# A change to a kernel

A Trainium2 kernel in raw Bass. Each change is traced through the code before it is run; then its result is given, and at the end why.

## The inputs

The reference program's inputs, by name, type and shape:

~~~text
L0_attn_hidden_states: float32 [4, 512, 1024]
L0_attn_W_in: float32 [4096, 1024]
L0_attn_conv_w: float32 [2048, 4]
L0_attn_conv_b: float32 [2048]
L0_attn_Wx: float32 [96, 2048]
L0_attn_dt_ln_w: float32 [64]
L0_attn_b_ln_w: float32 [16]
L0_attn_c_ln_w: float32 [16]
L0_attn_Wdt: float32 [2048, 64]
L0_attn_dt_bias: float32 [2048]
L0_attn_A: float32 [2048, 16]
L0_attn_D_param: float32 [2048]
L0_attn_W_out: float32 [1024, 2048]
L0_ffn_W: float32 [1024, 1024]
L0_ffn_b: float32 [1024]
L0_ffn_A: float32 [64, 1024]
L0_ffn_B: float32 [1024, 64]
L0_ffn_gate_w: float32 [4, 1024]
L0_ffn_gate_b: float32 [4]
~~~

## The kernel

This version passes the check below. Parts that the changes do not touch are left out, as marked.

~~~python
from contextlib import ExitStack
import concourse.bass as bass
from concourse import mybir
F32 = mybir.dt.float32
F32R = mybir.dt.float32r
ALU = mybir.AluOpType
ACT = mybir.ActivationFunctionType
AX = mybir.AxisListType
P = 128
MIXER_EPS = 1e-6
LN_EPS = 1e-5
LORA_RANKS = (8, 16, 32, 64)
SOFTPLUS_CAP = 30.0
NSEQ, T, H, D, N, R = 4, 512, 1024, 2048, 16, 64
TT, HT, DT = T // P, H // P, D // P
GT = 4
NG = DT // GT
S = R + 2 * N
KC = 4
NR = len(LORA_RANKS)
WK = 4
IN_HEAD = range(DT)
def low_of(b, k):
    return ("x_low" if b else "x_first", (b, k))
UNITS = [(b, g, n) for b in range(NSEQ) for g in range(NG) for n in range(N)]
PER_SEQ = NG * N
BANKS, SCRATCH, RAW, SPLIT = 3, 4, 4, 4
DECAYS, TURNED, DRIVES = 3, 2, 3
ADDED = TT - 1
GATES_BEFORE = (4, 16, 8, 4)
TURN_FIRST, ADD_FIRST = 30, 4
ENGINES = ("PE", "DVE", "ACT", "POOL", "SP")
class Once:
    def __init__(self, engine):
        self.engine, self.reached = engine, {}
    def wait_ge(self, semaphore, value):
        if self.reached.get(id(semaphore), 0) < value:
            self.engine.wait_ge(semaphore, value)
            self.reached[id(semaphore)] = value
class Plan:
    DELAY = {"PE": 0.25, "DVE": 0.13, "ACT": 0.13, "POOL": 0.15, "SP": 2.0}
    def __init__(self):
        self.pieces, self.work = {}, {e: [] for e in ENGINES}
        self.count, self.total = {}, {}
        self.pools = {"bank": BANKS, "scratch": SCRATCH, "raw": RAW, "split": SPLIT}
        self.place, self.before, self.prior = {}, {}, {}
        self.weights = []
    def put(self, engine, due, us, stage, key, needs=(), take=(), give=(), spare=0, kb=0):
        assert (stage, key) not in self.pieces, (stage, key)
        self.pieces[stage, key] = dict(engine=engine, due=due, us=us, name=(stage, key), needs=list(needs), take=list(take),
                                       give=list(give), spare=spare, kb=kb, order=len(self.pieces))
    def arrange(self):
        def e_of(name):
            return self.pieces[name]["engine"]
# ... lines 55 to 116 left out
def make_plan():
    plan = Plan()
    put = plan.put
    uses = {}
    def raw_weight(what, due, last, kb=256):
        n = uses[what] = uses.get(what, 0) + 1
        w = (what, n)
        plan.weights.append(dict(kind="raw", what=what, free=last, key=w))
        put("SP", due, 0.35, "raw_load", ("raw", w), take=[("raw", w)], kb=kb)
        return w
# ... lines 127 to 139 left out
    def split_product(stage, key, tile, due, needs, scratch):
        source, s = (lambda k: ("x1_low", (key[0], k))) if stage == "f_mm" else (lambda k: low_of(key[0], k)), key[0]
        for k in range(HT):
            if k % WK == 0:
                w, there = split_weight((tile, k // WK), due + k * 0.3, (stage, (*key, k + WK - 1)))
            put("PE", due + k * 0.3, 0.69, stage, (*key, k), [there, source(k), *(needs if k == 0 else [(stage, (*key, k - 1))])],
                take=[("bank", (stage, key))] if k == 0 else scratch if k == HT - 1 else [],
                give=[("split", w)] if k % WK == WK - 1 else [], spare=1 if k == 0 else 0)
    def products(b):
        return [(stage, (b, j, HT - 1)) for stage in ("u_mm", "g_mm") for j in range(DT)]
    def u_job(b, j, due):
        key = (b, j)
        split_product("u_mm", key, j, due, [], [("scratch", ("u", key))])
        put("ACT", due + 3, 0.69, "u_tap", key, [("u_mm", (b, j, HT - 1)), ("taps", 0)])
        put("DVE", due + 3.5, 2.18, "u_conv", key, [("u_tap", key)])
        put("ACT", due + 4, 0.53, "u_tanh", key, [("u_conv", key)])
        put("DVE", due + 4.5, 0.585, "u_silu", key, [("u_tanh", key)] + ([("o_mm", (b - 2, h, DT - 1)) for h in range(HT)] if b > 1 else []),
            give=[("bank", ("u_mm", key)), ("scratch", ("u", key))])
        return 8 * 0.69
    def g_job(b, j, due):
        key = (b, j)
        split_product("g_mm", key, DT + j, due, [], [("scratch", ("g", key))])
        put("ACT", due + 3, 0.5, "g_tanh", key, [("g_mm", (b, j, HT - 1))])
        put("DVE", due + 3.5, 0.57, "g_silu", key, [("g_tanh", key)], give=[("bank", ("g_mm", key))])
        put("SP", due + 4, 0.35, "g_store", key, [("g_silu", key)], give=[("scratch", ("g", key))], kb=256)
        return 8 * 0.69
    def ssm_job(b, due):
        whole = [("u_silu", (b, j)) for j in range(DT)]
        ws = [raw_weight(("w_x", i), due - 6, ("ssm_mm", (b, TT - 1)), 192) for i in range(DT // WK)]
        for tt in range(TT):
            put("PE", due + tt * 0.1, 3.6, "ssm_mm", (b, tt), whole + [("raw_load", ("raw", w)) for w in ws] if tt == 0 else
                [("ssm_mm", (b, tt - 1))], take=[("bank", ("ssm_mm", b))] if tt == 0 else [],
                give=[("raw", w) for w in ws] if tt == TT - 1 else [])
        put("ACT", due + 0.4, 0.5, "ssm_copy", b, [("ssm_mm", (b, TT - 1))] + ([("ssm_turn_b", b - 1)] if b else []) + (
            [("route_mask", b - 2)] if b > 1 else []), give=[("bank", ("ssm_mm", b))])
        put("DVE", due + 0.5, 3.0, "ssm_stat", b, [("ssm_copy", b)] + ([("ssm_turn_dt", b - 1)] if b else []) + (
            [("route_turn", b - 2)] if b > 1 else []))
        put("ACT", due + 0.6, 2.8, "ssm_sqrt", b, [("ssm_stat", b)])
        put("DVE", due + 0.7, 4.5, "ssm_norm", b, [("ssm_sqrt", b)])
        put("PE", due + 0.8, 0.45, "ssm_turn_dt", b, [("ssm_norm", b)], take=[("bank", ("ssm_turn_dt", b))])
        put("PE", due + 0.8, 0.45, "ssm_turn_b", b, [("ssm_norm", b)],
            take=[("bank", ("ssm_turn_b", b)), ("scratch", ("b_cols", b))])
        put("ACT", due + 0.9, 0.67, "dt_cols", b, [("ssm_turn_dt", b)] + ([("delta_mm", (b - 1, NG - 1, t)) for t in range(GT)] if b else []),
            give=[("bank", ("ssm_turn_dt", b))])
        put("ACT", due + 1.0, 0.67, "b_cols", b, [("ssm_turn_b", b)], give=[("bank", ("ssm_turn_b", b))])
        put("SP", due + 1, 0.35, "b_store", b, [("b_cols", b)], give=[("scratch", ("b_cols", b))], kb=32)
        return TT * 3.6 + 1.0
    def delta_job(b, g, half, due):
        tiles, old = (2 * half, 2 * half + 1), []
        if (b, g) >= (0, 2):
            b0, g0 = (b, g - 2) if g >= 2 else (b - 1, g + 2)
            old = [("decay", (UNITS.index((b0, g0, N - 1)), t)) for t in tiles] + [("du", (b0, g0))]
        beside = [("scan", (UNITS.index((b, g - 1, 4 * half + 1)), 0))] if g else []
        for t in tiles:
            key = (b, g, t)
            put("PE", due, 1.0, "delta_mm", key, [("dt_cols", b), *old, *beside, *[("delta_mm", (b, g, t - 1))] * (t % 2)],
                take=[("bank", ("delta_mm", (b, g, x))) for x in tiles] if t % 2 == 0 else [])
            put("DVE", due + 0.6, 0.645, "d_min", key, [("delta_mm", key), *old])
        put("ACT", due + 0.9, 2.3, "d_exp", (b, g, half), [("d_min", (b, g, t)) for t in tiles])
        put("ACT", due + 0.9, 2.6, "d_ln", (b, g, half), [("d_exp", (b, g, half))])
        for t in tiles:
            put("DVE", due + 1.2, 0.655, "d_max", (b, g, t), [("d_ln", (b, g, half))], give=[("bank", ("delta_mm", (b, g, t)))])
    def y_job(b, g, t, due):
        key, last = (b, g, t), UNITS.index((b, g, N - 1))
        put("SP", due - 3, 0.35, "g_load", key, [("g_store", (b, g * GT + t)), ("drive", last)],
            take=[("scratch", ("y", key))], spare=1, kb=256)
        put("PE", due, 0.45, "y_turn", key, [("add", (last, tt)) for tt in range(ADDED)] + [("sum", last)],
            take=[("bank", ("y_turn", key))])
        put("DVE", due + 0.3, 0.655, "y_skip", key, [("y_turn", key), ("du", (b, g))], give=[("bank", ("y_turn", key))])
        put("POOL", due + 2, 1.23, "y_gate", key, [("g_load", key), ("y_skip", key)], give=[("scratch", ("y", key))])
    def turn_back(name, s, h, due, needs):
        key = (s, h)
        product = ("bank", (name + "_mm", key))
        put("ACT", due, 0.56, name + "_copy", key, needs, give=[product])
        put("PE", due + 1, 0.45, name + "_turn", key, [(name + "_copy", key)], take=[("bank", (name + "_turn", key))],
            give=[("scratch", (name, key))])
        put("DVE", due + 1.5, 0.585, name + "_add", key, [(name + "_turn", key), ("rows_load", s)] + (
            [("x1_turn", (s, i)) for i in range(HT)] if name == "f" else []), give=[("bank", (name + "_turn", key))])
        return 0.45
    def out_job(s, h, due):
        key = (s, h)
        for k in range(DT):
            last = ("o_mm", (s, h, k | (WK - 1)))
            if k % WK == 0:
                w = raw_weight(("w_out", h, k // WK), due + 0.4 * k - 4, last)
            put("PE", due + 0.4 * k, 0.86, "o_mm", (s, h, k), [("raw_load", ("raw", w))] + (
                [("o_mm", (s, h, k - 1))] if k else [("y_gate", (s, j // GT, j % GT)) for j in range(DT)]),
                take=[("bank", ("o_mm", key))] if k == 0 else [("scratch", ("o", key))] if k == DT - 1 else [],
                give=[("raw", w)] if k % WK == WK - 1 else [], spare=1 if k == 0 else 0)
        return DT * 0.86 + turn_back("o", s, h, due + 6.5, [("o_mm", (s, h, DT - 1))])
    def ffn_job(s, h, due):
        split_product("f_mm", (s, h), 2 * DT + h, due, [("route_mm", (s, TT - 1))], [])
        put("PE", due + 3, 0.53, "f_lora", (s, h), [("lora_cols", s), ("f_mm", (s, h, HT - 1))], take=[("scratch", ("f", (s, h)))])
        return 8 * 0.69 + 0.53 + turn_back("f", s, h, due + 3.5, [("f_lora", (s, h))])
    def norm(name, s, due):
        added = [("o_add" if name == "ln1" else "f_add", (s, h)) for h in range(HT)]
        for i in range(TT):
            put("DVE", due + 0.1 * i, 1.4, name + "_stats", (s, i), added)
        put("DVE", due + 0.5, 0.3, name + "_var", s, [(name + "_stats", (s, i)) for i in range(TT)] + (
            [("ln1_norm", (s, TT - 1))] if name == "ln2" else [("ln2_norm", (s - 1, TT - 1))] if s else []))
        put("ACT", due + 0.6, 2.8, name + "_sqrt", s, [(name + "_var", s)])
        put("DVE", due + 0.7, 0.5, name + "_shift", s, [(name + "_sqrt", s)])
        for i in range(TT):
            put("ACT", due + 0.8 + 0.1 * i, 1.1, name + "_norm", (s, i), [(name + "_shift", s)])
    def x1_job(s, h, due):
        key = (s, h)
        old = products(s + 1) if s + 1 < NSEQ else [("f_mm", (s - 1, i, HT - 1)) for i in range(HT)]
        put("PE", due, 0.45, "x1_turn", key, [("ln1_norm", (s, TT - 1)), *old], take=[("bank", ("x1_turn", key))])
        put("ACT", due + 0.3, 0.59, "x1_high", key, [("x1_turn", key), *old])
        put("DVE", due + 0.6, 0.585, "x1_low", key, [("x1_high", key)], give=[("bank", ("x1_turn", key))])
        return 0.45
    def route_job(s, due):
        ws = [raw_weight(("route", i), due - 5, ("route_mm", (s, TT - 1)), 136) for i in range(HT // WK)]
        for tt in range(TT):
# ... lines 254 to 268 left out
    def beside(b):
        s, jobs = b - 1, []
        if 0 <= b < NSEQ:
            first = max(GATES_BEFORE[b], 8)
            jobs += [(5.5, lambda due, j=j: g_job(b, j, due)) for j in range(GATES_BEFORE[b], first)]
        if s >= 0:
            jobs += [(14.2, lambda due, h=h: out_job(s, h, due)) for h in range(HT)]
        if 0 <= b < NSEQ:
            jobs += [(5.5, lambda due, j=j: g_job(b, j, due)) for j in range(first, DT)]
        if s >= 0:
            jobs += [(4.0, lambda due: norm("ln1", s, due))]
            jobs += [(0.9, lambda due, h=h: x1_job(s, h, due)) for h in range(HT)]
            jobs += [(16.5, lambda due: route_job(s, due))]
            jobs += [(6.5, lambda due, h=h: ffn_job(s, h, due)) for h in range(HT)]
            jobs += [(0.0, lambda due: norm("ln2", s, due + 6))]
        if b + 1 < NSEQ:
            if b >= 0:
                jobs += [(4.0, lambda due: load_x(b + 1, due))]
            gates = GATES_BEFORE[b + 1] if b >= 0 else 0
            for j in range(DT):
                jobs += [(5.5, lambda due, j=j: u_job(b + 1, j, due))]
                jobs += [(5.5, lambda due, i=i: g_job(b + 1, i, due)) for i in range(j * gates // DT, (j + 1) * gates // DT)]
            jobs += [(20.0, lambda due: ssm_job(b + 1, due))]
            jobs += [(2.0, lambda due, half=half: delta_job(b + 1, 0, half, due)) for half in range(2)]
            jobs += [(5.5, lambda due, j=j: g_job(b + 1, j, due)) for j in range(gates, GATES_BEFORE[b + 1])]
        total, at = sum(cost for cost, _ in jobs), 0.0
        start, steps = (-150, 140) if b < 0 else (4 * PER_SEQ * b, 4 * PER_SEQ - 60)
        for cost, job in jobs:
            job(start + steps * at / total)
            at += cost
    def load_x(b, due):
        old = [("f_mm", (b - 2, h, HT - 1)) for h in range(HT)] if b > 1 else products(0) if b else []
        for k in range(HT):
            put("SP", due - 4 + 0.1 * k, 0.35, "raw_load", ("x", (b, k)), take=[("raw", (b, k))], kb=256)
            put("ACT", due + 0.1 * k, 0.62, "x_high", (b, k), [("raw_load", ("x", (b, k))), *old])
            put("POOL" if b else "DVE", due + 0.1 * k, 1.28 if b else 0.69, *low_of(b, k), [("x_high", (b, k))], give=[("raw", (b, k))])
    load_x(0, -200)
    put("SP", -185, 1.5, "consts", 0)
    put("DVE", -180, 0.5, "taps", 0, [("consts", 0)])
    put("SP", -20, 0.35, "rows_load", 0, kb=2048)
    for b in range(-1, NSEQ + 1):
        beside(b)
    for s in range(NSEQ):
        due = 4 * PER_SEQ * (s + 2) - 40
        put("SP", due, 0.35, "rows_store", s, [("ln2_norm", (s, TT - 1))], kb=2048)
        if s + 1 < NSEQ:
            put("SP", due + 1, 0.35, "rows_load", s + 1, [("rows_store", s)], kb=2048)
    for s, (b, g, n) in enumerate(UNITS):
        q = 4 * s
        put("SP", q - 10, 0.35, "fetch", s, [("b_store", b)] + ([("drive", s - 2)] if s > 1 else []), kb=256)
        if n == 0:
            put("POOL", q - 8.5, 4.95, "du", (b, g), [("d_max", (b, g, t)) for t in range(GT)] +
                [("u_silu", (b, g * GT + t)) for t in range(GT)] + ([("drive", s - 1)] if s else []))
# ... lines 322 to 332 left out
        for tt in range(TT):
# ... lines 334 to 344 left out
def build_mixer_ffn(nc, ins, out):
    x_rows, x_cols = ins["x_rows"], ins["x_cols"]
    plan = make_plan()
    place, before, count = plan.place, plan.before, plan.count
    with ExitStack() as ctx:
        def sbuf(name, shape, dtype=F32):
            return ctx.enter_context(nc.sbuf_tensor(name, shape, dtype))
        def psum(name, shape):
            return ctx.enter_context(nc.psum_tensor(name, shape, F32))
        def sem(name):
            return ctx.enter_context(nc.semaphore(name))
        b_rows_dram = nc.dram_tensor("b_rows", [NSEQ, N, T], F32, kind="Internal").ap()
        split_dram = nc.dram_tensor("w_split", [2 * DT + HT, HT // WK, P, 2, WK * P], F32, kind="Internal").ap()
        gates_dram = nc.dram_tensor("gates", [NSEQ, DT, P, T], F32, kind="Internal").ap()
        rows = sbuf("rows", [P, TT, H])
        cols_high = sbuf("cols_high", [P, HT, T], F32R)
        cols_low = sbuf("cols_low", [P, HT, T], F32R)
        raw = [sbuf(f"w_raw{i}", [P, WK * P]) for i in range(RAW)]
        split = [sbuf(f"w_split{i}", [P, 2, WK * P], F32R) for i in range(SPLIT)]
        chan = [sbuf(f"channels{i}", [P, DT, T]) for i in range(2)]
# ... lines 365 to 369 left out
        scratch = [sbuf(f"scratch{i}", [P, T]) for i in range(SCRATCH)]
# ... lines 371 to 398 left out
        banks = [psum(f"bank{i}", [P, T]) for i in range(BANKS)]
        state_banks = [psum(f"state_t{i}", [P, GT * P]) for i in range(TURNED)]
        decay = [psum(f"decay{i}", [P, T]) for i in range(DECAYS)]
        DMAS = ("raw_load", "w_load", "w_store", "g_store", "g_load", "rows_load", "rows_store", "b_store", "fetch", "consts")
        signal = {stage: sem(f"{stage}_done") for stage in plan.total if stage not in DMAS}
        raw_loaded = [sem(f"raw_loaded{i}") for i in range(RAW)]
        split_loaded = [sem(f"split_loaded{i}") for i in range(SPLIT)]
        split_stored = [sem(f"split_stored{i}") for i in range(SPLIT)]
        gate_stored = [sem(f"gate_stored{i}") for i in range(SCRATCH)]
        gate_loaded = [sem(f"gate_loaded{i}") for i in range(SCRATCH)]
        b_loaded = [sem(f"b_loaded{i}") for i in range(2)]
        rows_loaded, b_stored, out_stored, const_loaded = (
            sem("rows_loaded"), sem("b_stored"), sem("out_stored"), sem("const_loaded"))
        identity_zeroed, identity_made = sem("identity_zeroed"), sem("identity_made")
        vector_chain = sem("vector_chain")
        landed, stores, raised = {}, {}, {}
        for _, stage, key in plan.work["SP"]:
            if stage == "consts":
                continue
# ... lines 418 to 424 left out
                to, by = gate_stored[place["scratch", ("g", key)]], 16
            elif stage == "g_load":
                to, by = gate_loaded[place["scratch", ("y", key)]], 16
            elif stage == "fetch":
                to, by = b_loaded[key % 2], 16
            else:
                to, by = {"rows_load": rows_loaded, "b_store": b_stored, "rows_store": out_stored}[stage], 16
            raised[id(to)] = raised.get(id(to), 0) + by
            landed[stage, key] = (to, raised[id(to)])
        def read(s, tt):
            return done("add", (s, tt)) if tt < ADDED else done("scale", s)
        def done(stage, key):
            return landed[stage, key] if (stage, key) in landed else (signal[stage], count[stage, key])
# ... lines 438 to 443 left out
        CONSTS = 16 * len(consts)
# ... lines 445 to 451 left out
        def k_tiles(slot, cols=P):
            return slot[:, 0:WK * cols].rearrange("p (k m) -> p k m", k=WK)
        block = ctx.enter_context(nc.Block())
        @block.sync
        def _(engine):
            e = Once(engine)
            def load_consts():
                for dst, src in consts:
                    engine.dma_start(dst, src).then_inc(const_loaded, 16)
            for _, stage, key in plan.work["SP"]:
                if stage == "consts":
                    load_consts()
                elif stage == "raw_load":
# ... lines 465 to 478 left out
                        engine.dma_start(k_tiles(slot), ins["w_out"][h][:, i * WK:(i + 1) * WK, :]).then_inc(arrived, 16)
# ... lines 480 to 482 left out
                    else:
                        i = what[0][1]
                        both = k_tiles(slot, R + NR)
                        engine.dma_start(both[:, :, 0:R], ins["lora_a"][:, i * WK:(i + 1) * WK, :]).then_inc(arrived, 16)
                        engine.dma_start(both[:, :, R:R + NR], ins["gate_w"][:, i * WK:(i + 1) * WK, :]).then_inc(arrived, 16)
                elif stage == "w_store":
                    pair = split[place["split", key]]
                    e.wait_ge(*done("w_low", key))
                    engine.dma_start(split_dram[key[0]], pair[:, :, :].bitcast(F32)).then_inc(split_stored[place["split", key]], 16)
                elif stage == "w_load":
                    pair = split[place["split", key]]
# ... lines 494 to 500 left out
                elif stage == "g_store":
                    i = place["scratch", ("g", key)]
                    e.wait_ge(*done("g_silu", key))
                    engine.dma_start(gates_dram[key], scratch[i][:, :]).then_inc(gate_stored[i], 16)
                elif stage == "g_load":
                    b, g, t = key
# ... lines 507 to 511 left out
                elif stage == "b_store":
                    i = place["scratch", ("b_cols", key)]
                    e.wait_ge(*done("b_cols", key))
                    engine.dma_start(b_rows_dram[key, :, :], scratch[i][0:N, :]).then_inc(b_stored, 16)
                elif stage == "fetch":
                    b, g, n = UNITS[key]
                    e.wait_ge(*done("b_store", b))
                    if key > 1:
                        e.wait_ge(*done("drive", key - 2))
                    engine.dma_start(b_bcast[key % 2][:, :], b_rows_dram[b, n, :].partition_broadcast(P)).then_inc(b_loaded[key % 2], 16)
                elif stage == "rows_load":
                    if key:
                        e.wait_ge(*done("rows_store", key - 1))
                    engine.dma_start(rows[:, :, :], x_rows[key].rearrange("(a p) h -> p a h", p=P)).then_inc(rows_loaded, 16)
                elif stage == "rows_store":
                    e.wait_ge(*done("ln2_norm", (key, TT - 1)))
                    engine.dma_start(out[key].rearrange("(a p) h -> p a h", p=P), rows[:, :, :]).then_inc(out_stored, 16)
            for semaphore in [out_stored, b_stored, *gate_stored, *split_stored]:
                if id(semaphore) in raised:
                    e.wait_ge(semaphore, raised[id(semaphore)])
        @block.tensor
        def _(engine):
            e = Once(engine)
            def bank_of(stage, key):
                if before["bank", (stage, key)] is not None:
                    e.wait_ge(*done(*before["bank", (stage, key)]))
                return banks[place["bank", (stage, key)]]
            def turned(bank, tiles):
                for i, tile in enumerate(tiles):
                    last = engine.transpose(bank[0:tile.shape[1], i * P:(i + 1) * P], tile, identity[:, :])
                return last
            e.wait_ge(identity_made, 1)
            for _, stage, key in plan.work["PE"]:
# ... lines 545 to 551 left out
                    turned(state_banks[i % TURNED], [states[:, t, tt * P:(tt + 1) * P] for t in range(GT)]).then_inc(signal["turn"])
                elif stage in ("u_mm", "g_mm", "f_mm"):
                    b, j, k = key
                    bank = banks[place["bank", (stage, (b, j))]]
                    if k == 0:
                        bank_of(stage, (b, j))
                    if k == 0 and stage == "f_mm":
                        e.wait_ge(*done("route_mm", (b, TT - 1)))
                    w = slot_of[stage, (b, j, k | (WK - 1))]
                    e.wait_ge(*done("w_low" if w[1] <= kept_at[w[0]] else "w_load", w))
                    high, low = (k_tiles(split[place["split", w]][:, i, :]) for i in range(2))
                    e.wait_ge(*(done("x1_low", (b, k)) if stage == "f_mm" else done(*low_of(b, k))))
                    first, last = k == 0, k == HT - 1 and stage != "f_mm"
                    engine.matmul(bank[:, :], high[:, k % WK, :], cols_high[:, k, :], start=first, stop=False)
                    engine.matmul(bank[:, :], high[:, k % WK, :], cols_low[:, k, :], start=False, stop=False)
                    engine.matmul(bank[:, :], low[:, k % WK, :], cols_high[:, k, :], start=False, stop=last).then_inc(signal[stage])
                elif stage == "f_lora":
                    h = key[1]
                    half, col = h // (HT // 2), h % (HT // 2) * P
                    bank = banks[place["bank", ("f_mm", key)]]
                    e.wait_ge(*done("lora_cols", key[0]))
                    engine.matmul(bank[:, :], lora_b[half * R:(half + 1) * R, col:col + P],
                                  lora_cols[half * R:(half + 1) * R, :], start=False, stop=True).then_inc(signal["f_lora"])
                elif stage == "o_mm":
                    s, h, k = key
                    bank = banks[place["bank", ("o_mm", (s, h))]]
                    if k == 0:
                        bank_of("o_mm", (s, h))
                        for j in range(DT):
                            e.wait_ge(*done("y_gate", (s, j // GT, j % GT)))
                    w = raw_of["o_mm", (s, h, k | (WK - 1))][0]
                    e.wait_ge(*done("raw_load", ("raw", w)))
                    tile = k_tiles(raw[place["raw", w]])
                    engine.matmul(bank[:, :], tile[:, k % WK, :], chan[s % 2][:, k, :], start=(k == 0),
                                  stop=(k == DT - 1)).then_inc(signal["o_mm"])
                elif stage in ("o_turn", "f_turn"):
                    name = stage[0]
                    bank = bank_of(stage, key)
                    e.wait_ge(*done(name + "_copy", key))
                    cols = scratch[place["scratch", (name, key)]]
                    turned(bank, [cols[:, tt * P:(tt + 1) * P] for tt in range(TT)]).then_inc(signal[stage])
                elif stage == "y_turn":
                    b, g, t = key
                    bank = bank_of(stage, key)
                    for tt in range(ADDED):
                        e.wait_ge(*done("add", (UNITS.index((b, g, N - 1)), tt)))
                    e.wait_ge(*done("sum", UNITS.index((b, g, N - 1))))
                    turned(bank, [y_acc[:, tt, t * P:(t + 1) * P] for tt in range(TT)]).then_inc(signal["y_turn"])
                elif stage == "delta_mm":
# ... lines 601 to 605 left out
                    engine.matmul(bank[:, :], wdt[half * R:(half + 1) * R, col:col + P],
                                  dt_cols[half * R:(half + 1) * R, :], start=True, stop=True).then_inc(signal["delta_mm"])
                elif stage == "ssm_mm":
                    b, tt = key
# ... lines 610 to 615 left out
                    for k in range(DT):
                        w = raw_of["ssm_mm", (b, TT - 1)][k // WK]
                        e.wait_ge(*done("raw_load", ("raw", w)))
                        m = engine.matmul(dst[:, tt, :], chan[b % 2][:, k, tt * P:(tt + 1) * P],
                                          k_tiles(raw[place["raw", w]], S)[:, k % WK, :], start=(k == 0), stop=(k == DT - 1))
# ... lines 621 to 634 left out
                elif stage == "route_mm":
                    s, tt = key
                    C = R + NR
# ... lines 638 to 648 left out
                                              k_tiles(raw[place["raw", w]], C)[:, k % WK, :],
# ... lines 650 to 658 left out
        def _(engine):
            e = Once(engine)
            linked = 0
            for _, stage, key in plan.work["DVE"]:
# ... lines 663 to 703 left out
                elif stage == "u_silu":
# ... lines 705 to 707 left out
                    if b > 1:
                        for h in range(HT):
                            e.wait_ge(*done("o_mm", (b - 2, h, DT - 1)))
                    engine.scalar_tensor_tensor(chan[b % 2][:, j, :], bank[:, :], 1.0, conv[:, :], ALU.add, ALU.mult).then_inc(signal["u_silu"])
                elif stage == "g_silu":
                    bank, gate = banks[place["bank", ("g_mm", key)]], scratch[place["scratch", ("g", key)]]
                    e.wait_ge(*done("g_tanh", key))
                    engine.scalar_tensor_tensor(gate[:, :], gate[:, :], 1.0, bank[:, :], ALU.add, ALU.mult).then_inc(signal["g_silu"])
                elif stage == "d_min":
# ... lines 717 to 719 left out
                    if (b, g) >= (0, 2):
                        b0, g0 = (b, g - 2) if g >= 2 else (b - 1, g + 2)
                        e.wait_ge(*done("decay", (UNITS.index((b0, g0, N - 1)), t)))
                        e.wait_ge(*done("du", (b0, g0)))
                    engine.tensor_scalar(delta[:, g % 2, t, :], bank[:, :], dt_bias[:, j:j + 1], SOFTPLUS_CAP,
# ... lines 725 to 732 left out
                    j = g * GT + t
                    u, bank = chan[b % 2][:, j, :], banks[place["bank", ("y_turn", key)]]
                    e.wait_ge(*done("y_turn", key))
                    e.wait_ge(*done("du", (b, g)))
                    engine.scalar_tensor_tensor(u, u, d_param[:, j:j + 1], bank[:, :], ALU.mult, ALU.add).then_inc(signal["y_skip"])
                elif stage in ("o_add", "f_add"):
                    s, h = key
                    dst = rows[:, :, h * P:(h + 1) * P]
                    e.wait_ge(*done("rows_load", s))
                    e.wait_ge(*done(stage[0] + "_turn", key))
                    if stage == "f_add":
                        for h2 in range(HT):
                            e.wait_ge(*done("x1_turn", (s, h2)))
                    bank = banks[place["bank", (stage[0] + "_turn", key)]]
                    engine.tensor_tensor(dst, bank[:, :].rearrange("p (a q) -> p a q", a=TT), dst, ALU.add).then_inc(signal[stage])
                elif stage in ("ln1_stats", "ln2_stats"):
                    s, tt = key
                    for h in range(HT):
                        e.wait_ge(*done("o_add" if stage == "ln1_stats" else "f_add", (s, h)))
                    for i in range(H // 512):
                        engine.bn_stats(ln_stats[:, tt, i, :], rows[:, tt, i * 512:(i + 1) * 512]).then_inc(vector_chain)
                        linked += 1
                    e.wait_ge(vector_chain, linked)
                    engine.bn_aggr(ln_mv[:, tt, :], ln_stats[:, tt, :, :]).then_inc(signal[stage])
                elif stage in ("ln1_var", "ln2_var"):
# ... lines 758 to 760 left out
                    elif key:
                        e.wait_ge(*done("ln2_norm", (key - 1, TT - 1)))
                    engine.tensor_scalar(ln_rstd[:, :], ln_mv[:, :, 1], LN_EPS, None, ALU.add).then_inc(signal[stage])
                elif stage in ("ln1_shift", "ln2_shift"):
# ... lines 765 to 773 left out
                    engine.tensor_tensor(cols_low[:, k, :], raw[place["raw", key]][:, :], cols_high[:, k, :].bitcast(F32),
                                         ALU.subtract).then_inc(signal["x_first"])
# ... lines 776 to 778 left out
                    engine.tensor_tensor(cols_low[:, h, :], banks[place["bank", ("x1_turn", key)]][:, :],
                                         cols_high[:, h, :].bitcast(F32), ALU.subtract).then_inc(signal["x1_low"])
# ... lines 781 to 868 left out
        def _(engine):
            e = Once(engine)
            def scratch_of(holder):
                prior = before["scratch", holder]
                if prior is not None:
                    e.wait_ge(*done(*prior))
                return scratch[place["scratch", holder]]
            def products_done(b):
                for j in range(DT):
                    e.wait_ge(*done("u_mm", (b, j, HT - 1)))
                    e.wait_ge(*done("g_mm", (b, j, HT - 1)))
            for _, stage, key in plan.work["ACT"]:
# ... lines 881 to 966 left out
                    b, g, half = key
                    e.wait_ge(*done("d_exp", key))
                    for t in (2 * half, 2 * half + 1):
                        m = engine.activation(delta[:, g % 2, t, :], delta[:, g % 2, t, :], ACT.Ln, bias=1.0)
                    m.then_inc(signal["d_ln"])
                elif stage in ("o_copy", "f_copy"):
                    s, h = key
                    cols = scratch_of((stage[0], key))
                    e.wait_ge(*(done("o_mm", (s, h, DT - 1)) if stage == "o_copy" else done("f_lora", key)))
                    bias = 0.0 if stage == "o_copy" else ffn_b[:, h:h + 1]
                    engine.activation(cols[:, :], banks[place["bank", (stage[0] + "_mm", key)]][:, :], ACT.Identity,
                                      bias=bias).then_inc(signal[stage])
                elif stage in ("ln1_norm", "ln2_norm"):
                    s, tt = key
                    e.wait_ge(*done(stage[:3] + "_shift", s))
# ... lines 982 to 986 left out
                elif stage == "x1_high":
                    s, h = key
                    e.wait_ge(*done("x1_turn", key))
                    if s + 1 < NSEQ:
                        products_done(s + 1)
                    else:
                        for h2 in range(HT):
                            e.wait_ge(*done("f_mm", (s - 1, h2, HT - 1)))
                    engine.activation(cols_high[:, h, :], banks[place["bank", ("x1_turn", key)]][:, :], ACT.Copy).then_inc(signal["x1_high"])
                elif stage == "route_copy":
                    C = R + NR
                    e.wait_ge(*done("route_mm", (key, TT - 1)))
                    e.wait_ge(*done("ssm_turn_b", min(key + 1, NSEQ - 1)))
                    if key == NSEQ - 1:
                        e.wait_ge(*done("route_mask", key - 1))
# ... lines 1002 to 1006 left out
                elif stage == "lora_cols":
                    e.wait_ge(*done("route_turn", key))
                    if key:
                        for h in range(HT):
                            e.wait_ge(*done("f_lora", (key - 1, h)))
                    engine.activation(lora_cols[:, :], banks[place["bank", ("route_turn", key)]][:, :], ACT.Copy).then_inc(signal["lora_cols"])
                else:
# ... lines 1014 to 1052 left out
                    engine.tensor_tensor(y, y, gate[:, :], ALU.mult).then_inc(signal["y_gate"])
# ... lines 1054 to 1056 left out
                    engine.tensor_tensor(pair[:, 1, :], raw[place["raw", key]][:, :], pair[:, 0, :].bitcast(F32),
                                         ALU.subtract).then_inc(signal["w_low"])
# ... lines 1059 to 1061 left out
                    engine.tensor_tensor(cols_low[:, k, :], raw[place["raw", key]][:, :], cols_high[:, k, :].bitcast(F32),
                                         ALU.subtract).then_inc(signal["x_low"])
                else:
                    raise AssertionError(stage)
def kernel(**inputs):
# ... lines 1067 to 1069 left out
    P = 128
# ... lines 1071 to 1073 left out
    D = g["L0_attn_W_out"].shape[1]
    R = g["L0_attn_dt_ln_w"].shape[0]
    def lhs_tiles(w):
        m, k = w.shape
        return w.reshape(m // P, P, k // P, P).transpose(0, 3, 2, 1)
    def by_partition(v):
        return np.moveaxis(v.reshape(-1, P, *v.shape[1:]), 0, 1)
    def on_halves(w):
        return np.concatenate(np.split(w, 2, axis=1), axis=0)
# ... lines 1083 to 1086 left out
        "w_out": lhs_tiles(g["L0_attn_W_out"]),
# ... lines 1088 to 1106 left out
    ins = {k[3:]: nc.dram_tensor(k, v.shape, mybir.dt.from_np(v.dtype), kind="ExternalInput").ap()
           for k, v in arrays.items()}
    out = nc.dram_tensor("out", x.shape, F32, kind="ExternalOutput").ap()
# ... lines 1110 to 1113 left out
~~~

## The check

Each version is built for the chip and then run in the instruction-level simulator with its race detector on. The run must end, and the outputs must be finite and agree with the reference within bounds. A version can fail by a data race, a semaphore race, a deadlock, NaN or inf, wrong values, a read of memory that it has not written, or a refusal by the build. The simulator fills memory that was never written with NaN and refuses most reads of bytes that still belong to an earlier tile.

## Change 1, to the kernel above

~~~diff
--- before.py
+++ after.py
@@ -27,8 +27,9 @@
 BANKS, SCRATCH, RAW, SPLIT = 3, 4, 4, 4
 DECAYS, TURNED, DRIVES = 3, 2, 3
 ADDED = TT - 1
-GATES_BEFORE = (4, 16, 8, 4)
-TURN_FIRST, ADD_FIRST = 30, 4
+GATES_BEFORE = (4, 12, 12, 12)
+TURN_FIRST, ADD_FIRST = 60, 4
+OUT_PARTS = [(range(DT),)] * (NSEQ - 1) + [(range(2 * GT), range(2 * GT, 3 * GT), range(3 * GT, DT))]
 ENGINES = ("PE", "DVE", "ACT", "POOL", "SP")
 class Once:
     def __init__(self, engine):
@@ -207,32 +208,30 @@
             take=[("bank", ("y_turn", key))])
         put("DVE", due + 0.3, 0.655, "y_skip", key, [("y_turn", key), ("du", (b, g))], give=[("bank", ("y_turn", key))])
         put("POOL", due + 2, 1.23, "y_gate", key, [("g_load", key), ("y_skip", key)], give=[("scratch", ("y", key))])
-    def turn_back(name, s, h, due, needs):
-        key = (s, h)
-        product = ("bank", (name + "_mm", key))
-        put("ACT", due, 0.56, name + "_copy", key, needs, give=[product])
+    def turn_back(name, key, due, needs):
+        put("ACT", due, 0.56, name + "_copy", key, needs, give=[("bank", (name + "_mm", key))])
         put("PE", due + 1, 0.45, name + "_turn", key, [(name + "_copy", key)], take=[("bank", (name + "_turn", key))],
             give=[("scratch", (name, key))])
-        put("DVE", due + 1.5, 0.585, name + "_add", key, [(name + "_turn", key), ("rows_load", s)] + (
-            [("x1_turn", (s, i)) for i in range(HT)] if name == "f" else []), give=[("bank", (name + "_turn", key))])
-        return 0.45
-    def out_job(s, h, due):
-        key = (s, h)
-        for k in range(DT):
+        put("DVE", due + 1.5, 0.585, name + "_add", key, [(name + "_turn", key), ("rows_load", key[0])] + (
+            [("x1_turn", (key[0], i)) for i in range(HT)] if name == "f" else []), give=[("bank", (name + "_turn", key))])
+    def out_job(s, h, part, due):
+        key, tiles = (s, h, part), OUT_PARTS[s][part]
+        for k in tiles:
             last = ("o_mm", (s, h, k | (WK - 1)))
             if k % WK == 0:
-                w = raw_weight(("w_out", h, k // WK), due + 0.4 * k - 4, last)
-            put("PE", due + 0.4 * k, 0.86, "o_mm", (s, h, k), [("raw_load", ("raw", w))] + (
-                [("o_mm", (s, h, k - 1))] if k else [("y_gate", (s, j // GT, j % GT)) for j in range(DT)]),
-                take=[("bank", ("o_mm", key))] if k == 0 else [("scratch", ("o", key))] if k == DT - 1 else [],
-                give=[("raw", w)] if k % WK == WK - 1 else [], spare=1 if k == 0 else 0)
-        return DT * 0.86 + turn_back("o", s, h, due + 6.5, [("o_mm", (s, h, DT - 1))])
+                w = raw_weight(("w_out", h, k // WK), due + 0.4 * (k - tiles[0]) - 4, last)
+            put("PE", due + 0.4 * (k - tiles[0]), 0.86, "o_mm", (s, h, k), [("raw_load", ("raw", w))] + (
+                [("o_mm", (s, h, k - 1))] if k > tiles[0] else [("y_gate", (s, j // GT, j % GT)) for j in tiles]),
+                take=[("bank", ("o_mm", key))] if k == tiles[0] else [("scratch", ("o", key))] if k == tiles[-1] else [],
+                give=[("raw", w)] if k % WK == WK - 1 else [], spare=1 if k == tiles[0] else 0)
+        turn_back("o", key, due + 0.4 * len(tiles), [("o_mm", (s, h, tiles[-1]))])
     def ffn_job(s, h, due):
-        split_product("f_mm", (s, h), 2 * DT + h, due, [("route_mm", (s, TT - 1))], [])
+        split_product("f_mm", (s, h), 2 * DT + h, due, [], [])
         put("PE", due + 3, 0.53, "f_lora", (s, h), [("lora_cols", s), ("f_mm", (s, h, HT - 1))], take=[("scratch", ("f", (s, h)))])
-        return 8 * 0.69 + 0.53 + turn_back("f", s, h, due + 3.5, [("f_lora", (s, h))])
+        turn_back("f", (s, h), due + 3.5, [("f_lora", (s, h))])
     def norm(name, s, due):
-        added = [("o_add" if name == "ln1" else "f_add", (s, h)) for h in range(HT)]
+        added = [("o_add", (s, h, part)) for h in range(HT) for part in range(len(OUT_PARTS[s]))] if name == "ln1" else [
+            ("f_add", (s, h)) for h in range(HT)]
         for i in range(TT):
             put("DVE", due + 0.1 * i, 1.4, name + "_stats", (s, i), added)
         put("DVE", due + 0.5, 0.3, name + "_var", s, [(name + "_stats", (s, i)) for i in range(TT)] + (
@@ -272,7 +271,8 @@
             first = max(GATES_BEFORE[b], 8)
             jobs += [(5.5, lambda due, j=j: g_job(b, j, due)) for j in range(GATES_BEFORE[b], first)]
         if s >= 0:
-            jobs += [(14.2, lambda due, h=h: out_job(s, h, due)) for h in range(HT)]
+            last = len(OUT_PARTS[s]) - 1
+            jobs += [(0.45 + 0.86 * len(OUT_PARTS[s][last]), lambda due, h=h: out_job(s, h, last, due)) for h in range(HT)]
         if 0 <= b < NSEQ:
             jobs += [(5.5, lambda due, j=j: g_job(b, j, due)) for j in range(first, DT)]
         if s >= 0:
@@ -291,8 +291,11 @@
             jobs += [(20.0, lambda due: ssm_job(b + 1, due))]
             jobs += [(2.0, lambda due, half=half: delta_job(b + 1, 0, half, due)) for half in range(2)]
             jobs += [(5.5, lambda due, j=j: g_job(b + 1, j, due)) for j in range(gates, GATES_BEFORE[b + 1])]
+        if 0 <= b < NSEQ and len(OUT_PARTS[b]) > 1:
+            jobs += [(0.45 + 0.86 * len(tiles), lambda due, h=h, part=part: out_job(b, h, part, due))
+                     for part, tiles in enumerate(OUT_PARTS[b][:-1]) for h in range(HT)]
         total, at = sum(cost for cost, _ in jobs), 0.0
-        start, steps = (-150, 140) if b < 0 else (4 * PER_SEQ * b, 4 * PER_SEQ - 60)
+        start, steps = (-150, 140) if b < 0 else (4 * PER_SEQ * b, 4 * PER_SEQ - 36)
         for cost, job in jobs:
             job(start + steps * at / total)
             at += cost
@@ -310,9 +313,10 @@
         beside(b)
     for s in range(NSEQ):
         due = 4 * PER_SEQ * (s + 2) - 40
-        put("SP", due, 0.35, "rows_store", s, [("ln2_norm", (s, TT - 1))], kb=2048)
+        for tt in range(TT):
+            put("SP", due, 0.35, "rows_store", (s, tt), [("ln2_norm", (s, tt))], kb=512)
         if s + 1 < NSEQ:
-            put("SP", due + 1, 0.35, "rows_load", s + 1, [("rows_store", s)], kb=2048)
+            put("SP", due + 1, 0.35, "rows_load", s + 1, [("rows_store", (s, tt)) for tt in range(TT)], kb=2048)
     for s, (b, g, n) in enumerate(UNITS):
         q = 4 * s
         put("SP", q - 10, 0.35, "fetch", s, [("b_store", b)] + ([("drive", s - 2)] if s > 1 else []), kb=256)
@@ -521,11 +525,13 @@
                     engine.dma_start(b_bcast[key % 2][:, :], b_rows_dram[b, n, :].partition_broadcast(P)).then_inc(b_loaded[key % 2], 16)
                 elif stage == "rows_load":
                     if key:
-                        e.wait_ge(*done("rows_store", key - 1))
+                        for tt in range(TT):
+                            e.wait_ge(*done("rows_store", (key - 1, tt)))
                     engine.dma_start(rows[:, :, :], x_rows[key].rearrange("(a p) h -> p a h", p=P)).then_inc(rows_loaded, 16)
                 elif stage == "rows_store":
-                    e.wait_ge(*done("ln2_norm", (key, TT - 1)))
-                    engine.dma_start(out[key].rearrange("(a p) h -> p a h", p=P), rows[:, :, :]).then_inc(out_stored, 16)
+                    s, tt = key
+                    e.wait_ge(*done("ln2_norm", key))
+                    engine.dma_start(out[s, tt * P:(tt + 1) * P, :], rows[:, tt, :]).then_inc(out_stored, 16)
             for semaphore in [out_stored, b_stored, *gate_stored, *split_stored]:
                 if id(semaphore) in raised:
                     e.wait_ge(semaphore, raised[id(semaphore)])
@@ -555,8 +561,6 @@
                     bank = banks[place["bank", (stage, (b, j))]]
                     if k == 0:
                         bank_of(stage, (b, j))
-                    if k == 0 and stage == "f_mm":
-                        e.wait_ge(*done("route_mm", (b, TT - 1)))
                     w = slot_of[stage, (b, j, k | (WK - 1))]
                     e.wait_ge(*done("w_low" if w[1] <= kept_at[w[0]] else "w_load", w))
                     high, low = (k_tiles(split[place["split", w]][:, i, :]) for i in range(2))
@@ -574,16 +578,18 @@
                                   lora_cols[half * R:(half + 1) * R, :], start=False, stop=True).then_inc(signal["f_lora"])
                 elif stage == "o_mm":
                     s, h, k = key
-                    bank = banks[place["bank", ("o_mm", (s, h))]]
-                    if k == 0:
-                        bank_of("o_mm", (s, h))
-                        for j in range(DT):
+                    part = [k in tiles for tiles in OUT_PARTS[s]].index(True)
+                    tiles = OUT_PARTS[s][part]
+                    bank = banks[place["bank", ("o_mm", (s, h, part))]]
+                    if k == tiles[0]:
+                        bank_of("o_mm", (s, h, part))
+                        for j in tiles:
                             e.wait_ge(*done("y_gate", (s, j // GT, j % GT)))
                     w = raw_of["o_mm", (s, h, k | (WK - 1))][0]
                     e.wait_ge(*done("raw_load", ("raw", w)))
                     tile = k_tiles(raw[place["raw", w]])
-                    engine.matmul(bank[:, :], tile[:, k % WK, :], chan[s % 2][:, k, :], start=(k == 0),
-                                  stop=(k == DT - 1)).then_inc(signal["o_mm"])
+                    engine.matmul(bank[:, :], tile[:, k % WK, :], chan[s % 2][:, k, :], start=(k == tiles[0]),
+                                  stop=(k == tiles[-1])).then_inc(signal["o_mm"])
                 elif stage in ("o_turn", "f_turn"):
                     name = stage[0]
                     bank = bank_of(stage, key)
@@ -736,7 +742,7 @@
                     e.wait_ge(*done("du", (b, g)))
                     engine.scalar_tensor_tensor(u, u, d_param[:, j:j + 1], bank[:, :], ALU.mult, ALU.add).then_inc(signal["y_skip"])
                 elif stage in ("o_add", "f_add"):
-                    s, h = key
+                    s, h = key[:2]
                     dst = rows[:, :, h * P:(h + 1) * P]
                     e.wait_ge(*done("rows_load", s))
                     e.wait_ge(*done(stage[0] + "_turn", key))
@@ -748,7 +754,10 @@
                 elif stage in ("ln1_stats", "ln2_stats"):
                     s, tt = key
                     for h in range(HT):
-                        e.wait_ge(*done("o_add" if stage == "ln1_stats" else "f_add", (s, h)))
+                        if stage == "ln2_stats":
+                            e.wait_ge(*done("f_add", (s, h)))
+                        for part in range(len(OUT_PARTS[s]) if stage == "ln1_stats" else 0):
+                            e.wait_ge(*done("o_add", (s, h, part)))
                     for i in range(H // 512):
                         engine.bn_stats(ln_stats[:, tt, i, :], rows[:, tt, i * 512:(i + 1) * 512]).then_inc(vector_chain)
                         linked += 1
@@ -970,9 +979,9 @@
                         m = engine.activation(delta[:, g % 2, t, :], delta[:, g % 2, t, :], ACT.Ln, bias=1.0)
                     m.then_inc(signal["d_ln"])
                 elif stage in ("o_copy", "f_copy"):
-                    s, h = key
+                    s, h = key[:2]
                     cols = scratch_of((stage[0], key))
-                    e.wait_ge(*(done("o_mm", (s, h, DT - 1)) if stage == "o_copy" else done("f_lora", key)))
+                    e.wait_ge(*(done("o_mm", (s, h, OUT_PARTS[s][key[2]][-1])) if stage == "o_copy" else done("f_lora", key)))
                     bias = 0.0 if stage == "o_copy" else ffn_b[:, h:h + 1]
                     engine.activation(cols[:, :], banks[place["bank", (stage[0] + "_mm", key)]][:, :], ACT.Identity,
                                       bias=bias).then_inc(signal[stage])
~~~

### Trace

1. The diff, in its order.
 - Constants: `GATES_BEFORE` becomes (4, 12, 12, 12), `TURN_FIRST` becomes 60, and `OUT_PARTS` gives s = 0..2 one part (0..15) and s = 3 three parts (0..7, 8..11, 12..15).
 - `turn_back`, `out_job`: o keys become (s, h, part); banks and scratch follow.
 - `ffn_job`, and later the PE block: the `route_mm` need and wait leave `f_mm`.
 - `norm` and the ln1 stats wait for every part's `o_add`.
 - `beside`: last-part jobs, early-part jobs, a longer span.
 - `rows_store`: one DMA per tt, all on `out_stored`; `rows_load` waits for four keys.
 - `o_mm`, `o_add`, `o_copy`: per-part start, stop, bank and key.

2. Gate coverage. For b = 0, `beside(-1)` has gates = 0 and then emits j = 0..3; `beside(0)` has first = 8 and emits 4..7 and 8..15. For b = 1, `beside(0)` spreads `range(j * 12 // 16, (j + 1) * 12 // 16)`, which covers 0..11 once; the closing `range(12, 12)` is empty; `beside(1)` has first = 12 and emits 12..15. Every (b, j) occurs once, so the `put` assertion holds. `TURN_FIRST` is used only in lines left out, so its effect cannot be traced.

3. Closures. Does `last` in the lambda change before the job runs? It is set once in that call of `beside`, and the jobs run in the same call. In the comprehension, `h` and `part` are bound as defaults. `beside(3)` emits parts 0 and 1 of s = 3, and `beside(4)` emits part 2, index `len(OUT_PARTS[3]) - 1 = 2`. The costs no longer use the removed return values.

4. Parts in PSUM. For s = 3, part 1: at k = 8 `bank_of("o_mm", (3, h, 1))` runs, start is true, and y_gate j = 8..11 are awaited; k = 11 has stop. Raw weight groups are k = 8..11, and `k | 3` = 11 matches the last key. Parts 0 (0..7) and 2 (12..15) also align to WK = 4. Each part holds a whole bank; the Trainium skill's PSUM page says `first_mm` clears a bank's bits, so a second group in that bank would matter, and the place key differs per part with release by `o_copy`. The copy waits for `o_mm (s, h, OUT_PARTS[s][part][-1])`, the stopping matmul. The scratch take `("o", key)` and the read `scratch_of((stage[0], key))` use the same three-part key.

5. Sums over parts. The transposed partials are added to `rows[:, :, h * P:(h + 1) * P]` three times by DVE. Is part 1's read of what part 0 wrote ordered? `o_add` names only `rows_load` and its own `o_turn`, and a DVE read after a DVE write needs more than program order. Between (3, 0, 0) and (3, 0, 1), parts for h = 1..7 come by due order. Each takes an o_mm bank and an o_turn bank from three, and an o_turn bank comes free only by `o_add`. Seven further turns cannot all find banks never freed by an add, so PE waits on an `o_add` count at or past that of (3, 0, 0) before the later turn, and DVE waits for that turn. The exact order is arrange's, left out; the printed lines give a path rather than a fault. For ln1, `norm` and the DVE code both wait for all 24 adds of s = 3.

6. The removed wait. x for b + 1 overwrites `cols_high` and `cols_low` once `f_mm (b - 1, h, 7)` are done; formerly that implied `route_mm`. Can a `route_mm` still be reading? An f bank is released by `f_copy`, which waits for `f_lora`, which waits for `lora_cols`, then `route_turn`, then `route_mm`. Three banks against eight h: `f_mm (s, 7)` cannot start until earlier f banks have gone round, and by then PE has passed an `f_lora` wait on `lora_cols`. The eighth f product therefore carries the route ordering. `f_mm` still reads only what `x1_low` has finished, and the `x1_low` piece follows `x1_high`. Whether f products could hold the banks that route needs is a matter for arrange; `spare=1` at k = 0 remains.

7. Chan reuse. `u_silu` for b = 2, 3 waits for `o_mm (b - 2, h, 15)`, and those sequences (0, 1) keep one part. In s = 3, `y_skip` writes its own j only, while an early part reads j whose `y_gate` it has awaited, so the addresses are disjoint.

8. Row stores, addresses. `out[s, tt * P:(tt + 1) * P, :]` is [128, 1024] and `rows[:, tt, :]` is [128, 1024]. Each waits for `ln2_norm (s, tt)`; the four row blocks are disjoint. Shapes and bytes agree with the old rearranged copy.

9. Row stores, semaphore. In the `landed` loop, the last branch gives `{"rows_store": out_stored}, 16`, with cumulative values. With put order kept on equal due times, s = 0 gets 16, 32, 48, 64 for tt = 0..3; s = 1 gets 80..128. Formerly there was one DMA of 16 per s, and `rows_load` waited on it before the next could be issued, so only one was ever in flight.

10. Now the waits. `rows_load` for key = 1 comes after all four stores on SP, because its needs name all four. It emits `e.wait_ge(out_stored, 16)`, then 32, 48, 64; `Once` drops none since each value is higher. What can satisfy 16? No wait on `out_stored` separates the four `dma_start` calls; only `ln2_norm (0, tt)` does, planned at 1.1 us apiece, while the DMA page of the Trainium skill puts about 2 us of fixed cost on each DMA. The same page says completion is not FIFO per issuing engine and that, with DMAs in flight sharing a semaphore, later engine completions can fill an earlier count. So 16 can be met by increments of store 1, 2 or 3 as well as store 0; 32 and 48 likewise.

11. Does the last wait cure it? At 64 all sixteen increments of all four have arrived, so the reload of `rows` does not overtake a store, and the data stay right. The waits at 16, 32 and 48 are nevertheless met by increments of several unordered DMAs. Other multi-DMA uses that are visible, such as the pair of route loads on `arrived`, sit on per-slot semaphores. The closing loop on `out_stored` waits only for the total, so s = 3 adds nothing.

12. Weighing. Steps 2 to 8 close on printed lines or lean on arrange without showing a fault. The remaining finding is step 10: intermediate waits on `out_stored` with four stores in flight, present on every run from the first `rows_load` after sequence 0. The forecast is that the race detector reports the semaphore there, although the numbers would come out right; the doubt is whether it treats one queue's increments as ordered.

Verdict before the run: it fails with a semaphore race (chance of passing: 34 in 100).

### Result

The version failed with a semaphore race.

~~~text
SemaphoreRace: SP (I-932) waits for semaphore $193 out_stored >= 16, which can be met by SP (I-919) (incremented it to 16) and also by SP (I-927) (incremented it to 64): on hardware the wait may pass after either.
~~~

## Trying a fix

Step 10 found it: I-932 is the `out_stored` wait at 16, emitted by `rows_load` 1 with four stores in flight; increments of I-919 (to 16) or I-927 (to 64) can meet it. Only the total, 64 for s = 0, identifies all four, so the intermediate waits must go.

~~~diff
--- before.py
+++ after.py
@@ -526,6 +526,5 @@
                 elif stage == "rows_load":
                     if key:
-                        for tt in range(TT):
-                            e.wait_ge(*done("rows_store", (key - 1, tt)))
+                        e.wait_ge(out_stored, max(landed["rows_store", (key - 1, tt)][1] for tt in range(TT)))
                     engine.dma_start(rows[:, :, :], x_rows[key].rearrange("(a p) h -> p a h", p=P)).then_inc(rows_loaded, 16)
                 elif stage == "rows_store":
~~~

`rows_load` 1, 2 and 3 now wait once, at 64, 128 and 192, which need every increment of the stores issued so far; later stores depend on the reload and come after that wait. No semaphore or memory is added. The maximum holds in whatever order the stores are planned. The main risk is a second fault hidden so far, in the three adds of s = 3 or the removed `route_mm` wait. Chance of passing: 83 in 100.

The patched version passed the check.

The run confirms that waiting only for each round's total satisfies the check; the patched version was not run on a chip. The wait for 64 already held back the reload, so the patch adds no order and only quiets the check. It gives up neither an overlap nor a part of the change: the four stores stay separate. One semaphore per tt, in `out_stored` and `landed`, is another place to mend.

## Why change 1 failed

A wait on a semaphore shared by DMAs in flight proves a given store landed only if it needs all their increments, or if those that it does not count are ordered after the wait or after those that it counts. The rule comes from the message, and the Trainium skill's DMA page agrees. Before the change each s had one store, and `rows_load` waited for it before the next was issued.

On a chip, the reload issues only after the wait for 64, when all 64 increments have arrived, so the early waits decide nothing: only the checker objects (not run).

The trace in hindsight. Step 10 decided it. Step 11, that the wait for 64 protects the reload, holds by the code, and the patched version rests on it.

Step 6's "formerly that implied `route_mm`" is true by the removed need and wait. Its "The eighth f product therefore carries the route ordering" and step 5's bank argument rest in part on `arrange`, left out. Step 3's "no longer" misleads: the costs in `jobs` did not use the return values before the change either. One sentence of step 11 is false: "Other multi-DMA uses that are visible" do not all sit on per-slot semaphores, since every DMA of `load_consts` raises the one `const_loaded`.

The result settles the doubt whether one queue's increments count as ordered: they do not. The pass of the patched version, with the other hunks unchanged, shows no fault of the kinds that steps 5 and 6 weighed, in the simulator; no hunk was tested alone.

To carry over. When one DMA is split into several that raise one semaphore, check every wait below the total of those in flight: its count can be made up of increments of any of them, unless those that it does not count are ordered after the wait or after those that it counts. The check reports this even if a later wait for the total protects the data.
